# A change to a kernel

A Trainium2 kernel in raw Bass. Each change is traced through the code before it is run; then its result is given, and at the end why.

## The inputs

The reference program's inputs, by name, type and shape:

~~~text
x: float32 [4, 256, 512]
ctx_4096: float32 [4, 64, 512]
g_xattn: float32 [2]
g_ffn: float32 [2]
L0_xattn_Wq: float32 [512, 4096]
L0_xattn_bq: float32 [4096]
L0_xattn_Wkv: float32 [512, 2048]
L0_xattn_bkv: float32 [2048]
L0_xattn_Wo: float32 [4096, 512]
L0_xattn_bo: float32 [512]
L0_ffn_w_gate_up: float32 [2752, 512]
L0_ffn_w_down: float32 [512, 1376]
L1_xattn_Wq: float32 [512, 4096]
L1_xattn_Wk: float32 [512, 1024]
L1_xattn_Wv: float32 [512, 1024]
L1_xattn_Wo: float32 [4096, 512]
L1_xattn_q_norm_w: float32 [128]
L1_xattn_k_norm_w: float32 [128]
L1_ffn_base_W: float32 [512, 512]
L1_ffn_gate_W: float32 [28, 512]
L1_ffn_lora_A: float32 [28, 8, 512]
L1_ffn_lora_B: float32 [28, 512, 8]
~~~

## The kernel

This version passes the check below. Parts that the changes do not touch are left out, as marked.

~~~python
import concourse.bass as bass
from concourse import mybir
from contextlib import ExitStack
F32 = mybir.dt.float32
F32R = mybir.dt.float32r
ALU = mybir.AluOpType
ACT = mybir.ActivationFunctionType
AX = mybir.AxisListType
PART = 128
BATCH, SEQ, HID = 4, 256, 512
CTX = 64
CH = HID // PART
NT = BATCH * SEQ // PART
HD = 128
NKV = 8
GH = 4
INNER = 1376
IC = 11
# ... lines 19 to 24 left out
KVW = CH * 2 * HD
QW = GH * HID
def f(ap):
    return ap.bitcast(F32)
# ... lines 29 to 43 left out
class LayerNorm:
    def __init__(self, k, sem):
        self.k = k
        self.stats, self.mv, self.ms, self.rstd, self.xn, self.turned, self.hi_done, self.split = (
            sem("ln_" + n) for n in ("stats", "mv", "ms", "rstd", "xn", "turned", "hi", "split"))
    def dve_stats(self, dve, c, t):
        k, m = self.k, NT * c + t
        dve.bn_stats(k.ln_st[:, t, :], k.x[:, t, :]).then_inc(self.stats, 1)
        dve.wait_ge(self.stats, m + 1)
        dve.bn_aggr(k.ln_mv[:, t, :], k.ln_st[:, t, :]).then_inc(self.mv, 1)
    def pool_rstd(self, pool, c, t):
        k, m = self.k, NT * c + t
        pool.wait_ge(self.mv, m + 1)
        pool.tensor_scalar(k.ln_rs[:, t:t + 1], k.ln_mv[:, t, 1:2], LN_EPS, None, ALU.add).then_inc(self.ms, 1)
        pool.wait_ge(self.ms, m + 1)
        pool.tensor_tensor(k.ln_rs[:, t:t + 1], k.ln_rs[:, t:t + 1], k.minus_half[:, 0:1], ALU.pow).then_inc(self.rstd, 1)
    def dve_norm(self, dve, c, t):
        k, m = self.k, NT * c + t
        dve.wait_ge(self.rstd, m + 1)
        if m >= 2:
            dve.wait_ge(self.turned, m - 1)
        dve.tensor_scalar(k.xn_tok[:, t % 2, :], k.x[:, t, :], k.ln_mv[:, t, 0:1], k.ln_rs[:, t:t + 1],
                          ALU.subtract, ALU.mult).then_inc(self.xn, 1)
    def pe_turn(self, pe, c, t, bank):
        k, m = self.k, NT * c + t
        pe.wait_ge(self.xn, m + 1)
        if m >= 2:
            pe.wait_ge(self.split, m - 1)
        for i in range(CH):
            last = pe.transpose(bank[:, i * PART:(i + 1) * PART], k.xn_tok[:, t % 2, i * PART:(i + 1) * PART], k.ident[:, :])
        last.then_inc(self.turned, 1)
    def act_hi(self, act, c, t, bank):
        k, m = self.k, NT * c + t
        act.wait_ge(self.turned, m + 1)
        act.activation(k.xnT[0][:, :, t * PART:(t + 1) * PART], bank.rearrange("p (c q) -> p c q", c=CH),
                       ACT.Copy).then_inc(self.hi_done, 1)
    def dve_lo(self, dve, c, t, bank):
        k, m = self.k, NT * c + t
# ... lines 82 to 110 stand in the diff
        sem(n) for n in ("ident0", "ident", "gates", "gbo", "ctx_hi", "ctx_lo", "bo_added"))
    kv_in, q_in, o_in, kv_hi, q_hi, o_hi, kv_lo, q_lo, o_lo, bqr_hi, bqr_lo, bias_in, bqk_zero = (
        sem("a0_" + n) for n in ("kv_in", "q_in", "o_in", "kv_hi", "q_hi", "o_hi", "kv_lo", "q_lo", "o_lo",
                                 "bqr_hi", "bqr_lo", "bias_in", "bqk_zero"))
    prep_full, prep_hi, prep_free, s_full, s_max, nb_ready, p_exp, p_rec, p_ready, pt_full, pt_hi, pt_lo, o_full, x_done = (
        sem("a0_" + n) for n in ("prep_full", "prep_hi", "prep_free", "s_full", "s_max", "nb", "p_exp", "p_rec",
                                 "p_ready", "pt_full", "pt_hi", "pt_lo", "o_full", "x_done"))
# ... lines 118 to 129 left out
    s_bank, pt_bank, o_bank = [k.bank[3], k.bank[4]], k.bank[5], [k.bank[6], k.bank[7]]
    raw = {"kv": k.raw_kv, "q": k.raw_q, "o": k.raw_o}
    wts = {"kv": k.w_kv, "q": k.w_q, "o": k.w_o}
    width = {"kv": KVW, "q": QW, "o": QW}
# ... lines 134 to 144 left out
    def ln_bank(t):
        return k.bank[t % 2]
    def spread(stat):
        return stat.unsqueeze(2).to_broadcast([PART, GH, CTX])
    def sync(sp):
        sp.dma_start(k.xn_tok[:, :, :].rearrange("p a b -> p (a b)"), k.d["ctxT"]).then_inc(in_ctx, 16)
        for kind in ("kv", "q", "o"):
            sp.dma_start(raw[kind][:, :], k.d["w0" + kind][0:PART, :]).then_inc(arrived[kind], 16)
# ... lines 153 to 155 left out
        sp.dma_start(k.gate_raw[:, :], k.d["gates"].to_broadcast([PART, 4])).then_inc(in_small, 16)
        sp.dma_start(k.bo[:, :], k.d["bo"].to_broadcast([PART, HID])).then_inc(in_small, 16)
        sp.dma_start(k.normw[:, :], k.d["normw"]).then_inc(in_small, 16)
        with sp.Fori(1, NKV) as g:
            for kind in ("kv", "q", "o"):
                sp.wait_ge(lo_of[kind], g * CONV[kind])
                sp.dma_start(raw[kind][:, :], k.d["w0" + kind][bass.ts(g, PART), :]).then_inc(arrived[kind], 16)
    def gpsimd(pool):
        def lo_piece(kind, g, i):
# ... lines 165 to 168 left out
            pool.tensor_tensor(wts[kind][1][:, s], raw[kind][:, s], f(wts[kind][0][:, s]), ALU.subtract).then_inc(lo_of[kind], 1)
        def bq_rows(g):
            pool.wait_ge(bqr_hi, g + 1)
            pool.tensor_tensor(by_head(k.bq_rep[1][:, :]), k.bias[:, 0:GH].unsqueeze(2).to_broadcast([PART, GH, 32]),
                               by_head(f(k.bq_rep[0][:, :])), ALU.subtract).then_inc(bqr_lo, 1)
        def body(g, nxt):
# ... lines 175 to 199 left out
        for t in range(NT):
            pool.wait_ge(ln.xn, t + 1)
# ... lines 202 to 208 left out
    def vector(dve):
        def conv(kind, g):
# ... lines 211 to 213 left out
            dve.tensor_copy(wts[kind][0][:, :], raw[kind][:, 0:width[kind]]).then_inc(hi_of[kind], 1)
# ... lines 215 to 218 left out
        def own_lo(kind, pieces):
            dve.wait_ge(hi_of[kind], 1)
            dve.tensor_tensor(wts[kind][1][:, :], raw[kind][:, 0:width[kind]], f(wts[kind][0][:, :]),
                              ALU.subtract).then_inc(lo_of[kind], pieces)
        def prep(base, fill):
# ... lines 224 to 236 left out
            else:
                _, h, pr = fill
# ... lines 239 to 243 left out
        def x_add(g, t):
            dve.wait_ge(o_full, NT * g + t + 1)
            dve.scalar_tensor_tensor(out=k.x[:, t, :], in0=o_bank[t % 2], scalar=k.gate[:, 0:1],
                                     in1=k.x[:, t, :], op0=ALU.mult, op1=ALU.add).then_inc(x_done, 1)
        def body(g, nxt):
            base = HEAD + FILLS * g
            for s in range(NT + 3):
                n = NT * g + s
                if s >= 4:
                    x_add(g, s - 4)
                    if not nxt:
                        dve.wait_ge(x_done, n - 3)
# ... lines 256 to 267 left out
                if 2 <= s < NT + 2:
                    t = s - 2
                    dve.wait_ge(pt_hi, n - 1)
                    dve.tensor_tensor(k.pT0[1][:, t % 2, :], pt_bank[:, 0:256], f(k.pT0[0][:, t % 2, :]),
                                      ALU.subtract).then_inc(pt_lo, 1)
# ... lines 273 to 284 left out
        dve.tensor_tensor(k.ctxT[1][:, :], ctx_raw, f(k.ctxT[0][:, :]), ALU.subtract).then_inc(ctx_lo, 1)
# ... lines 286 to 315 left out
        dve.wait_ge(x_done, NT * NKV)
# ... lines 317 to 321 left out
    def scalar(act):
        def prep(base, fill):
# ... lines 324 to 335 left out
            else:
                _, h, pr = fill
# ... lines 338 to 341 left out
        def body(g, nxt):
# ... lines 343 to 377 left out
    def tensor(pe):
        def prep(base, fill, g):
# ... lines 380 to 400 left out
            else:
                _, h, pr = fill
# ... lines 403 to 407 left out
        def body(g, first, nxt):
            base = HEAD + FILLS * g
            for s in range(NT + 3):
# ... lines 411 to 434 left out
                if s >= 3:
# ... lines 436 to 441 left out
                    if not (first and t < 2):
                        pe.wait_ge(x_done, n - 4)
# ... lines 444 to 455 left out
        for t in range(NT):
            ln.pe_turn(pe, 0, t, o_bank[t % 2])
        pe.wait_ge(ln.split, NT)
        body(0, True, True)
        with pe.Fori(1, NKV - 1) as g:
            body(g, False, True)
        body(NKV - 1, False, False)
        for t in range(NT - 3, NT):
            ln.pe_turn(pe, 1, t, ln_bank(t))
    run(nc, sync, gpsimd, vector, scalar, tensor)
def ffn0_buffers(k, scope, sb, pair):
    k.raw_gu1 = sb(scope, "raw_gu1", [CH * 2 * PART])
    k.w_gu = [pair(scope, f"w_gu{n}", [CH * 2 * PART]) for n in range(2)]
# ... lines 469 to 475 stand in the diff
    dn_hi, dn_lo = sem("f0_dn_hi"), sem("f0_dn_lo")
    gu_full, tanh_done, a_done, h_done = sem("f0_gu_full"), sem("f0_tanh"), sem("f0_a"), sem("f0_h")
    h_hi, h_lo, o_full, x_done = sem("f0_h_hi"), sem("f0_h_lo"), sem("f0_o_full"), sem("f0_x_done")
    STEPS = [(half, i) for half in range(2) for i in range(IC)]
# ... lines 480 to 485 stand in the diff
        full = min(i1, IC - 1) - i0
        out = [(slice(0, PART), i0, full)]
        if i1 == IC:
            out.append((slice(0, ILAST), IC - 1, 1))
        return out
    with nc.Block() as block:
        @block.sync
        def _(sp):
            def gu(n):
                _, i = STEPS[n]
                w = CH * 2 * width(i)
                if n >= 2:
                    sp.wait_ge(gu_wlo, n - 1)
                sp.dma_start(raws[n % 2][:, 0:w], k.d["w_gu"][:, i * 1024:i * 1024 + w]).then_inc(gu_in[n % 2], 16)
            gu(0)
# ... lines 501 to 507 stand in the diff
                    sp.dma_start(dst, src).then_inc(dn_in[j], 16)
                gu(2 + j)
            for n in range(5, len(STEPS)):
                gu(n)
        @block.gpsimd
        def _(pool):
            def w_lo(n):
                w = CH * 2 * width(STEPS[n][1])
# ... lines 516 to 539 stand in the diff
                w = CH * 2 * width(STEPS[n][1])
                dve.wait_ge(gu_in[n % 2], 16 * (n // 2 + 1))
                if n >= 2:
                    dve.wait_ge(gu_full, n - 1)
                dve.tensor_copy(k.w_gu[n % 2][0][:, 0:w], raws[n % 2][:, 0:w]).then_inc(gu_whi, 1)
            def dn(j):
                raw, i0, i1 = DN[j]
                dve.wait_ge(dn_in[j], 16 * len(dn_slices(i0, i1)))
                for rows, i, n in dn_slices(i0, i1):
                    last = dve.tensor_copy(k.w_dn[0][rows, i:i + n, :],
                                           raw[rows, (i - i0) * HID:(i - i0 + n) * HID].rearrange("p (n c) -> p n c", n=n))
                last.then_inc(dn_hi, 1)
            w_hi(0)
            w_hi(1)
# ... lines 554 to 561 stand in the diff
                                         op0=ALU.add, op1=ALU.mult).then_inc(a_done, 1)
                dve.wait_ge(a_done, n + 1)
                if n >= 2:
# ... lines 565 to 577 stand in the diff
                half, i = STEPS[n]
                p = slice(0, width(i))
                act.wait_ge(h_done, n + 1)
                act.activation(k.hT[0][p, i, :], k.f_h[p, n % 2, :], ACT.Copy).then_inc(h_hi, 1)
            for n, (half, i) in enumerate(STEPS):
                p = slice(0, width(i))
# ... lines 584 to 589 stand in the diff
                w, s = width(i), n % 2
                pe.wait_ge(gu_wlo, n + 1)
                if n >= 2:
                    pe.wait_ge(h_done, n - 1)
                wg = [v[:, 0:CH * 2 * w].rearrange("p (c n) -> p c n", c=CH) for v in k.w_gu[s]]
                for j, bank in enumerate((gate_bank[s], up_bank[s])):
                    for c in range(CH):
# ... lines 597 to 608 stand in the diff
                                pe.wait_ge(h_lo, IC * half + m + 1)
# ... lines 610 to 615 stand in the diff
    k.kT = pair(scope, "kT1", [BATCH, SEQ + CTX])
    k.v = pair(scope, "v1", [BATCH, 3, HD])
    k.pT = pair(scope, "pT1", [3, GH, SEQ])
    k.oT = pair(scope, "oT1", [GH, SEQ])
    k.q_raw, k.k_raw = sb(scope, "q_raw", [2, GH * HD]), sb(scope, "k_raw", [3, HD])
    k.p1 = sb(scope, "p1", [2, GH, SEQ + CTX])
# ... lines 622 to 628 stand in the diff
        "q_in", "kv_in", "o_in", "q_whi", "kv_whi", "o_whi", "q_wlo", "kv_wlo", "o_wlo")
    kv_full, kv_hi, kv_split, cx_full, cx_hi, cx_split = sems("kv_full", "kv_hi", "kv_split", "cx_full", "cx_hi", "cx_split")
    q_full, q_copied, pv_full, pv_hi, pv_split, d_full, x_added = sems(
        "q_full", "q_copied", "pv_full", "pv_hi", "pv_split", "d_full", "x_added")
    t_full, t_hi, t_split, kt_full, kt_hi, kt_split, qt_full, qt_hi, qt_split = sems(
        "t_full", "t_hi", "t_split", "kt_full", "kt_hi", "kt_split", "qt_full", "qt_hi", "qt_split")
    ssk_ready, rk_ms, rk_ready, k_scaled, ssq_ready, rq_ms, rq_ready = sems(
        "ssk", "rk_ms", "rk", "k_scaled", "ssq", "rq_ms", "rq")
# ... lines 637 to 643 stand in the diff
    flat = {"kv": [w[:, :, :].rearrange("p a b -> p (a b)") for w in k.w_kv],
            "q": [w[:, :, :].rearrange("p a b -> p (a b)") for w in k.w_q],
            "o": [w[:, :, :].rearrange("p a b -> p (a b)") for w in k.w_o]}
    cols = {"kv": CH * 2 * HD, "q": CH * GH * HD, "o": GH * HID}
    raw = {"kv": k.raw_kv, "q": k.raw_q, "o": k.raw_o}
# ... lines 649 to 654 left out
        name = kind if kind in ("kv", "cx") else f"{kind}{j}"
        return by[(y_start(b) + order.index(name)) % 2]
# ... lines 657 to 662 stand in the diff
        tile, hp = PAIRS[j]
        return slice(tile * GH + 2 * hp, tile * GH + 2 * hp + 2)
    def loop(eng, body, tail):
        body(0, True, True)
        with eng.Fori(1, NKV - 1) as g:
            body(g, False, True)
        body(NKV - 1, False, False)
        tail(NKV * BATCH)
    with nc.Block() as block:
        @block.sync
        def _(sp):
            for kind, src in (("kv", "w1kv"), ("q", "w1q"), ("o", "w1o")):
                sp.dma_start(raw[kind][:, 0:cols[kind]], k.d[src][0:PART, :]).then_inc(arrived[kind], 16)
            with sp.Fori(1, NKV) as g:
                for kind, src in (("o", "w1o"), ("kv", "w1kv"), ("q", "w1q")):
                    sp.wait_ge(wlo[kind], g * CONV[kind])
                    sp.dma_start(raw[kind][:, 0:cols[kind]], k.d[src][bass.ts(g, PART), :]).then_inc(arrived[kind], 16)
        @block.gpsimd
        def _(pool):
            def w_lo(kind, g):
                n = cols[kind] // CONV[kind]
                pool.wait_ge(whi[kind], g + 1)
                for i in range(CONV[kind]):
                    s = slice(i * n, (i + 1) * n)
                    pool.tensor_tensor(flat[kind][1][:, s], raw[kind][:, s], f(flat[kind][0][:, s]),
                                       ALU.subtract).then_inc(wlo[kind], 1)
            def body(g, first, nxt):
                for b in range(BATCH):
                    n = BATCH * g + b
                    pool.wait_ge(ssk_ready, n + 1)
# ... lines 693 to 704 stand in the diff
            pool.memset(f(k.v[0][64:PART, :, 2, :]), 0.0)
            pool.memset(f(k.v[1][64:PART, :, 2, :]), 0.0)
            pool.memset(f(k.pT[0][64:PART, 2, :, :]), 0.0)
            pool.memset(f(k.pT[1][64:PART, 2, :, :]), 0.0).then_inc(pad_zero, 1)
            pool.wait_ge(pad_zero, 1)
            pool.memset(k.rms_eps[:, :], HD * RMS_EPS)
# ... lines 711 to 717 stand in the diff
                dve.wait_ge(arrived[kind], 16 * g + 16)
                dve.tensor_copy(flat[kind][0][:, :], raw[kind][:, 0:cols[kind]]).then_inc(whi[kind], 1)
            def t_lo(n, b, j):
                hp, kt = divmod(j, 3)
                p = slice(0, 64 if kt == 2 else PART)
                dve.wait_ge(t_hi, 6 * (n - 1) + j + 1)
                dve.tensor_tensor(k.pT[1][p, kt, 2 * hp:2 * hp + 2, :],
                                  x_bank(b, "t", j)[p, :].rearrange("p (h q) -> p h q", h=2),
                                  f(k.pT[0][p, kt, 2 * hp:2 * hp + 2, :]), ALU.subtract).then_inc(t_split, 1)
            def pv_lo(n, b, hp):
                dve.wait_ge(pv_hi, 2 * (n - 1) + hp + 1)
                dve.tensor_tensor(k.oT[1][:, 2 * hp:2 * hp + 2, :],
                                  y_bank(b, "pv", hp)[:, :].rearrange("p (h q) -> p h q", h=2),
                                  f(k.oT[0][:, 2 * hp:2 * hp + 2, :]), ALU.subtract).then_inc(pv_split, 1)
            def x_add(n, b, j):
                t = 2 * ((b - 1) % BATCH) + j
                dve.wait_ge(d_full, 2 * (n - 1) + j + 1)
                dve.scalar_tensor_tensor(out=k.x[:, t, :], in0=y_bank(b, "d", j)[:, :], scalar=k.gate[:, 1:2],
                                         in1=k.x[:, t, :], op0=ALU.mult, op1=ALU.add).then_inc(x_added, 1)
# ... lines 737 to 761 left out
            def body(g, first, nxt):
                for b in range(BATCH):
# ... lines 764 to 766 left out
                    dve.tensor_tensor(k.v[1][:, b, 0:2, :], bank[:, :, HD:2 * HD], f(k.v[0][:, b, 0:2, :]),
                                      ALU.subtract).then_inc(kv_split, 1)
                    if b % 2 == 0:
                        dve.wait_ge(cx_hi, 2 * g + b // 2 + 1)
                        for i in range(2):
                            last = dve.tensor_tensor(k.v[1][0:64, b + i, 2, :],
                                                     y_bank(b, "cx")[64 * i:64 * i + 64, HD:2 * HD],
                                                     f(k.v[0][0:64, b + i, 2, :]), ALU.subtract)
                        last.then_inc(cx_split, 1)
                    nk = 3 if b % 2 == 0 else 2
                    for i in range(nk):
# ... lines 778 to 783 stand in the diff
                    dve.wait_ge(rk_ready, n + 1)
                    for i in range(nk):
# ... lines 786 to 791 left out
                    q_squares(n, b, 1)
                    if prev:
# ... lines 794 to 799 stand in the diff
                                                    in1=f(k.kT[0][:, b, 0:SEQ]), op0=ALU.mult, op1=ALU.subtract)
                    if b % 2 == 0:
                        last = dve.scalar_tensor_tensor(
                            out=k.kT[1][:, b:b + 2, SEQ:KEYS], in0=bank[:, SEQ:SEQ + 128].rearrange("p (b k) -> p b k", b=2),
                            scalar=k.qkw[:, 0:1], in1=f(k.kT[0][:, b:b + 2, SEQ:KEYS]), op0=ALU.mult, op1=ALU.subtract)
                    last.then_inc(kt_split, 1)
                    for tile in range(2):
                        dve.wait_ge(qt_hi, 2 * n + tile + 1)
                        dve.tensor_tensor(k.qT[1][:, tile, :, :],
                                          x_bank(b, "q", tile)[:, :].rearrange("p (h q) -> p h q", h=GH),
                                          f(k.qT[0][:, tile, :, :]), ALU.subtract).then_inc(qt_split, 1)
                        if prev and tile == 0:
                            pv_lo(n, b, 1)
                    if b == BATCH - 1 and nxt:
                        w_hi("kv", g + 1)
                    row_max(n, 0)
                    row_max(n, 1)
# ... lines 817 to 822 stand in the diff
                    scale_p(n, 1)
                    if prev:
                        x_add(n, b, 1)
                    row_max(n, 3)
                    scale_p(n, 2)
                    scale_p(n, 3)
# ... lines 829 to 841 stand in the diff
            loop(dve, body, tail)
        @block.scalar
        def _(act):
            def t_evac(n, b, j):
                hp, kt = divmod(j, 3)
                p = slice(0, 64 if kt == 2 else PART)
# ... lines 848 to 854 left out
            def body(g, first, nxt):
                for b in range(BATCH):
# ... lines 857 to 892 left out
                    for j, (tile, hp) in enumerate(PAIRS):
                        act.wait_ge(nb_ready, 4 * n + j + 1)
                        for h in (2 * hp, 2 * hp + 1):
                            i = tile * GH + h
                            last = act.activation(k.p1[:, tile, h, :], s_pair(j)[:, h % 2, :], ACT.Exp,
# ... lines 898 to 908 stand in the diff
        def _(pe):
            def turn(n, b, j, alone=False):
# ... lines 911 to 917 stand in the diff
                elif j == 3 or alone and j == 2:
                    pe.wait_ge(t_split, 6 * (n - 1) + j - 1)
                rows = 64 if kt == 2 else PART
                for hh in range(2):
                    for tile in range(2):
                        last = pe.transpose(x_bank(b, "t", j)[0:rows, (2 * hh + tile) * PART:(2 * hh + tile + 1) * PART],
                                            k.p1[:, tile, 2 * hp + hh, kt * PART:kt * PART + rows], k.ident[:, :])
                last.then_inc(t_full, 1)
            def p_v(n, b, hp, alone=False):
                pb = (b - 1) % BATCH
# ... lines 928 to 940 left out
            def scores(n, b, j):
# ... lines 942 to 944 left out
                if hp == 0:
                    pe.wait_ge(qt_split, 2 * n + tile + 1)
# ... lines 947 to 952 left out
            def body(g, first, nxt):
                for b in range(BATCH):
# ... lines 955 to 958 left out
                    if deep:
                        pe.wait_ge(x_added, 2 * (n - 2) + 1)
# ... lines 961 to 967 left out
                    if deep:
                        pe.wait_ge(x_added, 2 * (n - 2) + 2)
# ... lines 970 to 1001 left out
                    for tile in range(2):
# ... lines 1003 to 1005 left out
                        elif prev:
# ... lines 1007 to 1011 left out
                        if prev and tile == 0:
# ... lines 1013 to 1018 stand in the diff
                        out(n, b, 0)
# ... lines 1020 to 1023 left out
            def tail(n):
                for j in range(6):
                    turn(n, 0, j, alone=True)
# ... lines 1027 to 1034 stand in the diff
    k.w_base, k.w_ag, k.w_b = pair(scope, "w_base", [CH, HID]), pair(scope, "w_ag", [CH, 256]), pair(scope, "w_b", [2, HID])
    k.ag = sb(scope, "ag", [2, 256])
# ... lines 1037 to 1042 left out
def ffn1_phase(nc, k, sem):
    def sems(*names):
        return [sem("f1_" + n) for n in names]
    w_in, b_in, ag_in, base_hi, ag_hi, b_hi, w_lo, pad = sems("w_in", "b_in", "ag_in", "base_hi", "ag_hi", "b_hi", "w_lo", "pad")
    ag_full, ag_out, o_full, t_full, t_hi, t_lo, x_done, stored = sems(
# ... lines 1048 to 1050 left out
    o_bank, ag_bank, t_bank = k.bank[0:3], k.bank[3:5], k.bank[5:7]
    with nc.Block() as block:
        @block.sync
        def _(sp):
            sp.dma_start(k.raw_kv[:, 0:CH * (LR + NEXP)], k.d["w_ag"]).then_inc(ag_in, 16)
            sp.dma_start(k.raw_q[:, :], k.d["w_base"]).then_inc(w_in, 16)
            sp.dma_start(k.raw_o[:, 0:HID], k.d["w_b"][0:PART, :]).then_inc(b_in, 16)
            sp.dma_start(k.raw_o[0:R1, HID:2 * HID], k.d["w_b"][PART:LR, :]).then_inc(b_in, 16)
            for t in range(NT):
                sp.wait_ge(x_done, t + 1)
                sp.dma_start(k.out[t * PART:(t + 1) * PART, :], k.x[:, t, :]).then_inc(stored, 16)
            sp.wait_ge(stored, 16 * NT)
# ... lines 1063 to 1065 left out
        def _(pool):
            pool.iota(k.iota_i[:, :], pattern=[[1, NEXP]], base=0, channel_multiplier=0).then_inc(iota_i, 1)
            for w in k.w_ag:
                last = pool.memset(f(w[:, :, LR + NEXP:256]), 0.0)
            last.then_inc(pad, 1)
            pool.wait_ge(ag_hi, 1)
            pool.tensor_tensor(k.w_ag[1][:, :, 0:LR + NEXP], raw_ag, f(k.w_ag[0][:, :, 0:LR + NEXP]),
                               ALU.subtract).then_inc(w_lo, 1)
            pool.wait_ge(base_hi, 1)
            pool.tensor_tensor(k.w_base[1][:, :, :], raw_base, f(k.w_base[0][:, :, :]), ALU.subtract).then_inc(w_lo, 1)
            pool.wait_ge(b_hi, 1)
            pool.tensor_tensor(k.w_b[1][:, 0, :], k.raw_o[:, 0:HID], f(k.w_b[0][:, 0, :]), ALU.subtract)
            pool.tensor_tensor(k.w_b[1][0:R1, 1, :], k.raw_o[0:R1, HID:2 * HID], f(k.w_b[0][0:R1, 1, :]),
                               ALU.subtract).then_inc(w_lo, 1)
        @block.vector
        def _(dve):
# ... lines 1082 to 1092 left out
            dve.tensor_copy(k.w_b[0][0:R1, 1, :], k.raw_o[0:R1, HID:2 * HID]).then_inc(b_hi, 1)
            dve.wait_ge(iota_i, 1)
            link(dve.tensor_copy(k.iota[:, :], k.iota_i[:, :]))
            for s in range(NT + 2):
# ... lines 1097 to 1120 left out
                if 1 <= s <= NT:
# ... lines 1122 to 1124 left out
                    dve.tensor_tensor(k.hgT[1][0:R1, u, 1, :], t_bank[u][0:R1, PART:2 * PART],
                                      f(k.hgT[0][0:R1, u, 1, :]), ALU.subtract).then_inc(t_lo, 1)
                if s >= 2:
                    t = s - 2
                    dve.wait_ge(o_full, t + 1)
                    dve.scalar_tensor_tensor(out=k.x[:, t, :], in0=o_bank[t % 3][:, :], scalar=k.gate[:, 3:4],
                                             in1=k.x[:, t, :], op0=ALU.mult, op1=ALU.add).then_inc(x_done, 1)
        @block.scalar
        def _(act):
            for s in range(NT + 1):
                if s < NT:
                    act.wait_ge(ag_full, s + 1)
                    if s >= 2:
                        act.wait_ge(hg_done, s - 1)
                    act.activation(k.ag[:, s % 2, :], ag_bank[s % 2][:, 0:256], ACT.Copy).then_inc(ag_out, 1)
                    act.wait_ge(t_gap, s + 1)
                    act.activation(k.eg[:, s % 2, :], k.gap[:, s % 2, :], ACT.Exp).then_inc(exp_done, 1)
                if s >= 1:
                    u = (s - 1) % 2
                    act.wait_ge(t_full, s)
                    act.activation(k.hgT[0][:, u, 0, :], t_bank[u][:, 0:PART], ACT.Copy)
                    act.activation(k.hgT[0][0:R1, u, 1, :], t_bank[u][0:R1, PART:2 * PART], ACT.Copy).then_inc(t_hi, 1)
        @block.tensor
        def _(pe):
            pe.wait_ge(pad, 1)
            for s in range(NT + 2):
                if s < NT:
                    tok = slice(s * PART, (s + 1) * PART)
                    if s == 0:
                        pe.wait_ge(w_lo, 1)
                    if s >= 2:
                        pe.wait_ge(ag_out, s - 1)
                    for c in range(CH):
                        last = mm3(pe, ag_bank[s % 2][:, 0:256], [w[:, c, tok] for w in k.xnT],
                                   [w[:, c, :] for w in k.w_ag], c == 0, c == CH - 1)
                    last.then_inc(ag_full, 1)
                    if s == 0:
                        pe.wait_ge(w_lo, 2)
                    if s >= 3:
                        pe.wait_ge(x_done, s - 2)
                    for c in range(CH):
                        mm3(pe, o_bank[s % 3][:, :], [w[:, c, tok] for w in k.xnT], [w[:, c, :] for w in k.w_base],
                            c == 0, False)
                if 1 <= s <= NT:
                    u = (s - 1) % 2
                    pe.wait_ge(hg_done, s)
                    if s >= 3:
                        pe.wait_ge(t_lo, s - 2)
                    pe.transpose(t_bank[u][:, 0:PART], k.hg[:, u, 0:PART], k.ident[:, :])
                    pe.transpose(t_bank[u][0:R1, PART:2 * PART], k.hg[:, u, PART:LR], k.ident[:, :]).then_inc(t_full, 1)
                if s >= 2:
                    t = s - 2
                    if s == 2:
                        pe.wait_ge(w_lo, 3)
                    pe.wait_ge(t_lo, t + 1)
                    mm3(pe, o_bank[t % 3][:, :], [w[:, t % 2, 0, :] for w in k.hgT], [w[:, 0, :] for w in k.w_b], False, False)
                    mm3(pe, o_bank[t % 3][:, :], [w[0:R1, t % 2, 1, :] for w in k.hgT],
                        [w[0:R1, 1, :] for w in k.w_b], False, True).then_inc(o_full, 1)
def build(nc, d, out, phases=("attn0", "ffn0", "attn1", "ffn1")):
    k = Kernel()
    k.d = d
    with ExitStack() as stack:
        def sem(name):
# ... lines 1188 to 1203 left out
        k.bank = [k.psum[:, n * 512:(n + 1) * 512] for n in range(8)]
# ... lines 1205 to 1207 left out
        ln = LayerNorm(k, sem)
        if "attn0" in phases:
            with ExitStack() as scope:
                k.bo, k.gbo = sb(scope, "bo", [HID]), sb(scope, "gbo", [HID])
# ... lines 1212 to 1214 left out
                k.bqk = sb(scope, "bqk", [BATCH, GH, CTX], F32R)
                k.kvT = pair(scope, "kvT0", [2, BATCH * CTX])
                k.WK = pair(scope, "WK", [CH, BATCH, GH, CTX])
                k.VW = pair(scope, "VW", [GH // 2, BATCH, HID])
                k.p0 = sb(scope, "p0", [4, GH * CTX])
                k.mx0, k.nb0, k.sum0 = (sb(scope, n, [2, GH]) for n in ("mx0", "nb0", "sum0"))
                k.rinv0 = sb(scope, "rinv0", [4, GH])
                k.pT0 = pair(scope, "pT0", [2, 2 * PART])
                attn0_phase(nc, k, sem, ln)
# ... lines 1224 to 1237 stand in the diff
                return
        done = sem("out_done")
        with nc.Block() as block:
            @block.sync
            def _(sp):
                sp.dma_start(out.rearrange("(t p) c -> p t c", p=PART), k.x[:, :, :]).then_inc(done, 16)
                sp.wait_ge(done, 16)
def layouts(inputs):
# ... lines 1246 to 1255 left out
    half = NKV * HD
    biases = np.concatenate([a["L0_xattn_bq"].reshape(NKV, GH, HD).transpose(0, 2, 1),
                             bkv.reshape(2, NKV, HD).transpose(1, 2, 0)], 2).reshape(NKV * HD, GH + 2)
    gu = a["L0_ffn_w_gate_up"]
# ... lines 1260 to 1297 left out
~~~

## The check

Each version is built for the chip and then run in the instruction-level simulator with its race detector on. The run must end, and the outputs must be finite and agree with the reference within bounds. A version can fail by a data race, a semaphore race, a deadlock, NaN or inf, wrong values, a read of memory that it has not written, or a refusal by the build. The simulator fills memory that was never written with NaN and refuses most reads of bytes that still belong to an earlier tile.

## Change 1, to the kernel above

~~~diff
--- before.py
+++ after.py
@@ -82,29 +82,6 @@
         dve.wait_ge(self.hi_done, m + 1)
         dve.tensor_tensor(k.xnT[1][:, :, t * PART:(t + 1) * PART], bank.rearrange("p (c q) -> p c q", c=CH),
                           f(k.xnT[0][:, :, t * PART:(t + 1) * PART]), ALU.subtract).then_inc(self.split, 1)
-def ln_phase(nc, k, ln, c):
-    with nc.Block() as block:
-        @block.vector
-        def _(dve):
-            for t in range(NT):
-                ln.dve_stats(dve, c, t)
-            for t in range(NT):
-                ln.dve_norm(dve, c, t)
-                if t >= 1:
-                    ln.dve_lo(dve, c, t - 1, k.bank[(t - 1) % 4])
-            ln.dve_lo(dve, c, NT - 1, k.bank[(NT - 1) % 4])
-        @block.gpsimd
-        def _(pool):
-            for t in range(NT):
-                ln.pool_rstd(pool, c, t)
-        @block.tensor
-        def _(pe):
-            for t in range(NT):
-                ln.pe_turn(pe, c, t, k.bank[t % 4])
-        @block.scalar
-        def _(act):
-            for t in range(NT):
-                ln.act_hi(act, c, t, k.bank[t % 4])
 def attn0_phase(nc, k, sem, ln):
     in_ctx, in_x, in_small = sem("in_ctx"), [sem(f"in_x{t}") for t in range(4)], sem("in_small")
     ident0, ident, gates, gbo_done, ctx_hi, ctx_lo, bo_added = (
@@ -469,7 +446,7 @@
     k.w_dn = pair(scope, "w_dn", [IC, HID])
     k.hT = pair(scope, "hT", [IC, 512])
     k.f_tanh, k.f_a, k.f_h = (sb(scope, n, [2, 512]) for n in ("f_tanh", "f_a", "f_h"))
-def ffn0_phase(nc, k, sem):
+def ffn0_phase(nc, k, sem, ln):
     gu_in = [sem(f"f0_gu_in{n}") for n in range(2)]
     gu_whi, gu_wlo = sem("f0_gu_whi"), sem("f0_gu_wlo")
     dn_in = [sem(f"f0_dn_in{n}") for n in range(3)]
@@ -480,6 +457,8 @@
     raws = [k.raw_kv, k.raw_gu1]
     DN = [(k.raw_q, 0, 4), (k.raw_o, 4, 8), (k.raw_q, 8, 11)]
     gate_bank, up_bank, o_bank = [k.bank[0], k.bank[2]], [k.bank[1], k.bank[3]], k.bank[4:8]
+    def ln_bank(j):
+        return k.bank[j]
     def width(i):
         return ILAST if i == IC - 1 else PART
     def dn_slices(i0, i1):
@@ -501,7 +480,7 @@
             gu(1)
             for j, (raw, i0, i1) in enumerate(DN):
                 if j == 2:
-                    sp.wait_ge(dn_lo, 1)
+                    sp.wait_ge(dn_lo, 4)
                 for rows, i, n in dn_slices(i0, i1):
                     src = k.d["w_down"][i * PART:i * PART + rows.stop * n, :].rearrange("(n p) c -> p n c", n=n)
                     dst = raw[rows, (i - i0) * HID:(i - i0 + n) * HID].rearrange("p (n c) -> p n c", n=n)
@@ -516,24 +495,28 @@
                 pool.wait_ge(gu_whi, n + 1)
                 pool.tensor_tensor(k.w_gu[n % 2][1][:, 0:w], raws[n % 2][:, 0:w], f(k.w_gu[n % 2][0][:, 0:w]),
                                    ALU.subtract).then_inc(gu_wlo, 1)
-            def dn(j):
-                raw, i0, i1 = DN[j]
+            def dn(i):
+                j, p = i // 4, slice(0, width(i))
+                raw, i0, _ = DN[j]
                 pool.wait_ge(dn_hi, j + 1)
-                for rows, i, n in dn_slices(i0, i1):
-                    last = pool.tensor_tensor(k.w_dn[1][rows, i:i + n, :],
-                                              raw[rows, (i - i0) * HID:(i - i0 + n) * HID].rearrange("p (n c) -> p n c", n=n),
-                                              f(k.w_dn[0][rows, i:i + n, :]), ALU.subtract)
-                last.then_inc(dn_lo, 1)
+                pool.tensor_tensor(k.w_dn[1][p, i, :], raw[p, (i - i0) * HID:(i - i0 + 1) * HID],
+                                   f(k.w_dn[0][p, i, :]), ALU.subtract).then_inc(dn_lo, 1)
             w_lo(0)
             w_lo(1)
             for n, (half, i) in enumerate(STEPS):
                 if n + 2 < len(STEPS):
                     w_lo(n + 2)
-                if n in (1, 3, 5):
-                    dn(n // 2)
+                if n < IC - 1:
+                    dn(n)
+                if n == IC - 2:
+                    dn(IC - 1)
                 p = slice(0, width(i))
                 pool.wait_ge(h_hi, n + 1)
                 pool.tensor_tensor(k.hT[1][p, i, :], k.f_h[p, n % 2, :], f(k.hT[0][p, i, :]), ALU.subtract).then_inc(h_lo, 1)
+                if IC + 1 <= n < IC + 5:
+                    ln.pool_rstd(pool, 2, n - IC - 1)
+            for t in range(4, NT):
+                ln.pool_rstd(pool, 2, t)
         @block.vector
         def _(dve):
             def w_hi(n):
@@ -554,8 +537,8 @@
             for n, (half, i) in enumerate(STEPS):
                 if n + 2 < len(STEPS):
                     w_hi(n + 2)
-                if n in (1, 3, 5):
-                    dn(n // 2)
+                if n in (0, 2, 6):
+                    dn({0: 0, 2: 1, 6: 2}[n])
                 p, s = slice(0, width(i)), n % 2
                 dve.wait_ge(tanh_done, n + 1)
                 dve.scalar_tensor_tensor(out=k.f_a[p, s, :], in0=k.f_tanh[p, s, :], scalar=1.0, in1=gate_bank[s][p, :],
@@ -565,13 +548,25 @@
                     dve.wait_ge(h_lo, n - 1)
                 dve.scalar_tensor_tensor(out=k.f_h[p, s, :], in0=k.f_a[p, s, :], scalar=0.5, in1=up_bank[s][p, :],
                                          op0=ALU.mult, op1=ALU.mult).then_inc(h_done, 1)
+                if IC + 1 <= n < IC + 5:
+                    ln.dve_stats(dve, 2, n - IC - 1)
+                if IC + 2 <= n < IC + 6:
+                    ln.dve_norm(dve, 2, n - IC - 2)
+                if IC + 3 <= n < IC + 7:
+                    ln.dve_lo(dve, 2, n - IC - 3, o_bank[n - IC - 3])
                 if i == IC - 1:
                     for j in range(4):
                         dve.wait_ge(o_full, 4 * half + j + 1)
                         t = 4 * half + j
                         dve.scalar_tensor_tensor(out=k.x[:, t, :], in0=o_bank[j][:, :], scalar=k.gate[:, 2:3],
                                                  in1=k.x[:, t, :], op0=ALU.mult, op1=ALU.add).then_inc(x_done, 1)
-            dve.wait_ge(x_done, 8)
+                        dve.wait_ge(x_done, t + 1)
+                        if half == 1:
+                            ln.dve_stats(dve, 2, t)
+                            ln.dve_norm(dve, 2, t)
+                            if j >= 1:
+                                ln.dve_lo(dve, 2, t - 1, ln_bank(j - 1))
+            ln.dve_lo(dve, 2, NT - 1, ln_bank(3))
         @block.scalar
         def _(act):
             def hi(n):
@@ -584,6 +579,10 @@
                 act.wait_ge(gu_full, n + 1)
                 act.activation(k.f_tanh[p, n % 2, :], gate_bank[n % 2][p, :], ACT.Tanh, scale=0.5).then_inc(tanh_done, 1)
                 hi(n)
+                if IC + 3 <= n < IC + 7:
+                    ln.act_hi(act, 2, n - IC - 3, o_bank[n - IC - 3])
+            for j in range(4):
+                ln.act_hi(act, 2, 4 + j, ln_bank(j))
         @block.tensor
         def _(pe):
             for n, (half, i) in enumerate(STEPS):
@@ -597,12 +596,14 @@
                         last = mm3(pe, bank[0:w, :], [v[:, c, j * w:(j + 1) * w] for v in wg],
                                    [v[:, c, half * 512:(half + 1) * 512] for v in k.xnT], c == 0, c == CH - 1)
                 last.then_inc(gu_full, 1)
+                if IC + 3 <= n < IC + 7:
+                    ln.pe_turn(pe, 2, n - IC - 3, o_bank[n - IC - 3])
                 if i == IC - 1:
                     if half == 0:
-                        pe.wait_ge(dn_lo, len(DN))
+                        pe.wait_ge(dn_lo, IC)
                     for j in range(4):
                         if half == 1:
-                            pe.wait_ge(x_done, j + 1)
+                            pe.wait_ge(ln.split, 2 * NT + j + 1)
                         for m in range(IC):
                             p = slice(0, width(m))
                             if j == 0:
@@ -610,6 +611,11 @@
                             last = mm3(pe, o_bank[j][:, :], [v[p, m, j * PART:(j + 1) * PART] for v in k.hT],
                                        [v[p, m, :] for v in k.w_dn], m == 0, m == IC - 1)
                         last.then_inc(o_full, 1)
+                        if half == 1 and j >= 1:
+                            if j == 1:
+                                pe.wait_ge(h_done, len(STEPS))
+                            ln.pe_turn(pe, 2, 3 + j, ln_bank(j - 1))
+            ln.pe_turn(pe, 2, NT - 1, ln_bank(3))
 def attn1_buffers(k, scope, sb, pair):
     k.w_q, k.w_kv, k.w_o = pair(scope, "w1q", [CH, GH * HD]), pair(scope, "w1kv", [CH, 2 * HD]), pair(scope, "w1o", [GH, HID])
     k.qT = pair(scope, "qT1", [2, GH, PART])
@@ -622,7 +628,7 @@
     k.dump, k.rms_eps = sb(scope, "dump", [2 * GH + 3, HD]), sb(scope, "rms_eps", [2 * GH])
     k.ssk, k.rk = sb(scope, "ssk", [3]), sb(scope, "rk", [3])
     k.ssq, k.rq, k.mx, k.nb, k.rs, k.rinv = (sb(scope, n, [2 * GH]) for n in ("ssq", "rq", "mx", "nb", "rs", "rinv"))
-def attn1_phase(nc, k, sem):
+def attn1_phase(nc, k, sem, ln):
     def sems(*names):
         return [sem("a1_" + n) for n in names]
     q_in, kv_in, o_in, q_whi, kv_whi, o_whi, q_wlo, kv_wlo, o_wlo = sems(
@@ -637,7 +643,7 @@
     s_full, mx_ready, nb_ready, exp_done, rinv_ready, p_scaled, pad_zero = sems(
         "s_full", "mx", "nb", "exp", "rinv", "p_scaled", "pad_zero")
     CONV = {"kv": 2, "q": 4, "o": 4}
-    KEYS = SEQ + CTX
+    KEYS, UNITS = SEQ + CTX, NKV * BATCH
     bx, by = k.bank[4:6], k.bank[6:8]
     PAIRS = [(0, 0), (0, 1), (1, 0), (1, 1)]
     ctx4 = [w[:, :].rearrange("p (c n) -> p c n", c=CH) for w in k.ctxT]
@@ -657,6 +663,8 @@
     def x_bank(b, kind, j=0):
         at = {"t": j, "k": 6, "q": 7 + j}[kind]
         return bx[(9 * b + at) % 2]
+    def ln_bank(b, i):
+        return bx[(9 * b + 1 + i) % 2] if b < BATCH else bx[i]
     def s_pair(j):
         return k.psum[:, (j % 2) * 1024:(j % 2) * 1024 + 1024].rearrange("p (h n) -> p h n", h=2)[:, :, 0:KEYS]
     def stat(j):
@@ -693,12 +701,15 @@
                     pool.tensor_tensor(k.rk[:, :], k.ssk[:, :], k.rms_eps[:, 0:3], ALU.add).then_inc(rk_ms, 1)
                     pool.wait_ge(rk_ms, n + 1)
                     pool.tensor_tensor(k.rk[:, :], k.rk[:, :], k.minus_half[:, 0:3], ALU.pow).then_inc(rk_ready, 1)
+                    if not nxt and b >= 2:
+                        ln.pool_rstd(pool, 3, 2 * b - 4)
+                        ln.pool_rstd(pool, 3, 2 * b - 3)
+                    if b == 1:
+                        w_lo("o", g)
                     pool.wait_ge(ssq_ready, n + 1)
                     pool.tensor_tensor(k.rq[:, :], k.ssq[:, :], k.rms_eps[:, :], ALU.add).then_inc(rq_ms, 1)
                     pool.wait_ge(rq_ms, n + 1)
                     pool.tensor_tensor(k.rq[:, :], k.rq[:, :], k.minus_half[:, 0:8], ALU.pow).then_inc(rq_ready, 1)
-                    if b == 0:
-                        w_lo("o", g)
                     if b == BATCH - 1 and nxt:
                         w_lo("kv", g + 1)
                         w_lo("q", g + 1)
@@ -711,7 +722,7 @@
             pool.memset(k.ssk[:, :], 1.0).then_inc(pad_zero, 1)
             w_lo("kv", 0)
             w_lo("q", 0)
-            loop(pool, body, lambda n: None)
+            loop(pool, body, lambda n: [ln.pool_rstd(pool, 3, t) for t in range(4, NT)])
         @block.vector
         def _(dve):
             def w_hi(kind, g):
@@ -778,6 +789,9 @@
                         last = dve.tensor_tensor_reduce(k.dump[:, 2 * GH + i, :], k.k_raw[:, i, :], k.k_raw[:, i, :], 1.0, 0.0,
                                                         ALU.mult, ALU.add, k.ssk[:, i:i + 1])
                     last.then_inc(ssk_ready, 1)
+                    if not nxt and b >= 2:
+                        ln.dve_stats(dve, 3, 2 * b - 4)
+                        ln.dve_stats(dve, 3, 2 * b - 3)
                     if prev:
                         t_lo(n, b, 0)
                         t_lo(n, b, 1)
@@ -794,6 +808,9 @@
                         t_lo(n, b, 4)
                         t_lo(n, b, 5)
                         pv_lo(n, b, 0)
+                    if not nxt and b >= 2:
+                        ln.dve_norm(dve, 3, 2 * b - 4)
+                        ln.dve_norm(dve, 3, 2 * b - 3)
                     dve.wait_ge(kt_hi, n + 1)
                     bank = x_bank(b, "k")
                     last = dve.scalar_tensor_tensor(out=k.kT[1][:, b, 0:SEQ], in0=bank[:, 0:SEQ], scalar=k.qkw[:, 0:1],
@@ -817,6 +834,9 @@
                     scale_p(n, 0)
                     if prev:
                         x_add(n, b, 0)
+                    if not nxt and b >= 2:
+                        ln.dve_lo(dve, 3, 2 * b - 4, ln_bank(b, 0))
+                        ln.dve_lo(dve, 3, 2 * b - 3, ln_bank(b, 1))
                     row_max(n, 2)
                     if b == BATCH - 1 and nxt:
                         w_hi("q", g + 1)
@@ -829,13 +849,24 @@
                     if b == 0:
                         w_hi("o", g)
             def tail(n):
+                ln.dve_stats(dve, 3, 4)
+                ln.dve_stats(dve, 3, 5)
                 for j in range(6):
                     t_lo(n, 0, j)
+                ln.dve_norm(dve, 3, 4)
+                ln.dve_norm(dve, 3, 5)
                 for hp in range(2):
                     pv_lo(n, 0, hp)
+                for i in range(2):
+                    ln.dve_lo(dve, 3, 4 + i, ln_bank(4, i))
                 for j in range(2):
                     x_add(n, 0, j)
-                dve.wait_ge(x_added, 2 * n)
+                    dve.wait_ge(x_added, 2 * (n - 1) + j + 1)
+                    ln.dve_stats(dve, 3, 6 + j)
+                for j in range(2):
+                    ln.dve_norm(dve, 3, 6 + j)
+                for j in range(2):
+                    ln.dve_lo(dve, 3, 6 + j, ln_bank(4, j))
             dve.wait_ge(pad_zero, 2)
             w_hi("kv", 0)
             w_hi("q", 0)
@@ -898,11 +929,16 @@
                                                   bias=k.nb[:, i:i + 1], scale=k.rq[:, i:i + 1],
                                                   accum_out=k.rs[:, i:i + 1])
                         last.then_inc(exp_done, 1)
+                        if j == 1 and not nxt and b >= 2:
+                            ln.act_hi(act, 3, 2 * b - 4, ln_bank(b, 0))
+                            ln.act_hi(act, 3, 2 * b - 3, ln_bank(b, 1))
             def tail(n):
                 for j in range(6):
                     t_evac(n, 0, j)
                 for hp in range(2):
                     pv_evac(n, 0, hp)
+                for t in range(4, NT):
+                    ln.act_hi(act, 3, t, ln_bank(4, t % 2))
             act.wait_ge(pad_zero, 2)
             loop(act, body, tail)
         @block.tensor
@@ -911,7 +947,9 @@
                 hp, kt = divmod(j, 3)
                 if kt == 0:
                     pe.wait_ge(p_scaled, 4 * (n - 1) + 3 + hp)
-                if j < 2:
+                if isinstance(n, int) and n >= UNITS - 1 and j < 2:
+                    pe.wait_ge(ln.split, NT * 3 + 2 * (n - UNITS + 1) + j + 1)
+                elif j < 2:
                     pe.wait_ge(qt_split, 2 * n - 1 + j)
                 elif j == 4:
                     pe.wait_ge(t_split, 6 * (n - 1) + 4)
@@ -1013,6 +1051,10 @@
                             p_v(n, b, 1)
                     scores(n, b, 0)
                     scores(n, b, 1)
+                    if not nxt and b >= 2:
+                        pe.wait_ge(qt_split, 2 * n + 2)
+                        ln.pe_turn(pe, 3, 2 * b - 4, ln_bank(b, 0))
+                        ln.pe_turn(pe, 3, 2 * b - 3, ln_bank(b, 1))
                     if prev:
                         if b == 1:
                             pe.wait_ge(o_wlo, CONV["o"] * (g + 1))
@@ -1027,8 +1069,12 @@
                 pe.wait_ge(x_added, 2 * (n - 1))
                 for hp in range(2):
                     p_v(n, 0, hp, alone=True)
+                for i in range(2):
+                    ln.pe_turn(pe, 3, 4 + i, ln_bank(4, i))
                 for j in range(2):
                     out(n, 0, j)
+                for i in range(2):
+                    ln.pe_turn(pe, 3, 6 + i, ln_bank(4, i))
             pe.wait_ge(pad_zero, 2)
             loop(pe, body, tail)
 def ffn1_buffers(k, scope, sb, pair):
@@ -1224,14 +1270,12 @@
         if "ffn0" in phases:
             with ExitStack() as scope:
                 ffn0_buffers(k, scope, sb, pair)
-                ffn0_phase(nc, k, sem)
+                ffn0_phase(nc, k, sem, ln)
         if "attn1" in phases:
-            ln_phase(nc, k, ln, 2)
             with ExitStack() as scope:
                 attn1_buffers(k, scope, sb, pair)
-                attn1_phase(nc, k, sem)
+                attn1_phase(nc, k, sem, ln)
         if "ffn1" in phases:
-            ln_phase(nc, k, ln, 3)
             with ExitStack() as scope:
                 ffn1_buffers(k, scope, sb, pair)
                 ffn1_phase(nc, k, sem)
~~~

### Trace

1. Hunks in order.
 - `ln_phase` is removed, with its block boundaries.
 - `ffn0_phase` gains `ln`, and a local `ln_bank(j)` gives banks 0..3.
 - SP: the wait before the third down-weight load goes from `dn_lo` 1 to 4.
 - Pool: `dn` works per 128-row piece i, with `dn_lo` counting to 11; calls move to steps 0..9; `pool_rstd(2, t)` is added.
 - DVE: `dn` moves to steps 0, 2, 6; stats, norm and lo for c=2 are added, and the final wait changes.
 - ACT: `act_hi` for c=2 is added.
 - PE: `pe_turn` into `o_bank` (4..7) and then banks 0..3; waits on `dn_lo` 11, `ln.split` 17..20, `h_done` 22.
 - attn1: `UNITS`, `ln_bank(b, i)` over `bx`; c=3 stats, rstd, norm, turn, hi and lo in the last group and tail; `w_lo("o")` moves from b=0 to b=1; `turn` waits on `ln.split`.
 - `build` passes `ln` on and drops both `ln_phase` calls.

2. Does the new half-1 norm overwrite `xnT` that matmuls still need? Half 1 (steps 11..21) reads columns `half * 512:(half + 1) * 512`, so 512..1023. Tiles 0..3 write columns 0..511, last read at step 10. `act_hi` waits for `turned`, raised by a PE transpose issued at step 14 or later, and the Trainium skill's page "TensorE: Matmul & The Clock Gate" states that matmuls complete in program order. Tiles 4..7 are turned after all the gate/up matmuls of step 21. No clobber.

3. Are `o_bank` and banks 0..3 free when turned into? Tile 0 at step 14 goes to bank 4. Its `pe.wait_ge(self.xn, m + 1)` is 17, raised by `dve_norm(0)` at DVE step 13, after DVE waited on `x_done` for tile 0 in step 10, so the old read of bank 4 has ended. Half 1's down matmul into bank 4+j waits `ln.split` 17+j, after the last read by `dve_lo`. Tile 4 goes to bank 0 behind `h_done` 22, the last DVE read of gate/up; the tanh read comes earlier in that chain. Both uses are ordered.

4. Can the c=2 chain stall? Tile 0: stats at DVE step 12, rstd at Pool step 12, norm at DVE 13, turn at PE 14, hi at ACT 14, lo at DVE 14. `act_hi` follows `hi(14)`, which needs `h_done` 15, raised earlier in DVE step 14. Tile 2's norm at step 15 needs `turned` 17, from PE step 14. At the end, norm of tile 6 (j=2) needs `turned` 21: PE turns tile 4 after the j=1 down matmuls, on `xn` 21 from DVE j=0. Tile 6's turn needs `split` 21 from DVE j=1. This chain goes forward.

5. The down-weight stream. SP, by hand: gu(0), gu(1); j=0 loads `raw_q`, then `gu(2 + j)` is gu(2); j=1 loads `raw_o`, then gu(3); j=2 first executes `sp.wait_ge(dn_lo, 4)`, then loads `raw_q`, then gu(4); gu(5) onward follow. So gu(4) sits behind `dn_lo` 4 on the same queue. The value 4 is the right one for the buffer: pieces 0..3 all read `raw_q`. The question is whether Pool can reach 4 without gu(4).

6. Pool, by hand. Ahead of the loop: `w_lo(0)`, `w_lo(1)`. The order in a step is `w_lo(n + 2)`, then `dn(n)`, then the `h_hi` wait and the h subtract.
 - n=0: `w_lo(2)`, `dn(0)`: `dn_lo` = 1.
 - n=1: `w_lo(3)`, `dn(1)`: `dn_lo` = 2.
 - n=2: `w_lo(4)` comes first, with `pool.wait_ge(gu_whi, n + 1)`, that is `gu_whi` 5. `dn(2)` and `dn(3)` (step 3) are behind it.

7. Who raises `gu_whi` to 5? Only `w_hi(4)` on DVE, at step 2 through `w_hi(n + 2)`. It waits `dve.wait_ge(gu_in[n % 2], 16 * (n // 2 + 1))`: `gu_in[0]` at 48. That semaphore gets 16 each from gu(0), gu(2) and gu(4), so it stands at 32 until gu(4) is issued. The SP queue holds gu(4) behind `dn_lo` 4, and `dn_lo` stands at 2.

8. Could anything break the ring? `dn_lo` is incremented only in Pool's `dn`, once per piece, and the old code's several pieces per increment are gone. Pool cannot step past `w_lo(4)`, because the wait is an instruction on its own stream, issued before `dn(2)`. DVE's `dn(0)` at step 0 raises `dn_hi` but not `dn_lo`; `dn(1)` at DVE step 2 comes after `w_hi(4)`, and does not help either. In the old code Pool step 1 did `dn(0)` and raised `dn_lo` to 1, exactly what SP waited for, before `w_lo(4)`. Now SP waits on Pool (4 against 2), Pool waits on DVE (`gu_whi` 5 against 4), and DVE waits on SP's gu(4). The ring depends on no timing.

9. The remaining places, briefly. The per-piece Pool operand `raw[p, (i - i0) * HID:(i - i0 + 1) * HID]` is SBUF with 512 columns on both sides; the last piece uses ILAST rows, as the DVE copy wrote. Pool touches no PSUM in the added lines. In attn1, `turn` with n = 31 or 32 waits `ln.split` 24 + 2(n-31) + j + 1, so 25..28, matching the two tiles of b=3 and of the tail's predecessor; several lines around the banks are left out. `w_lo("o")` at b=1 is before PE's `o_wlo` wait at b=1 in program terms. attn1 is reached only after ffn0's block ends, so nothing there can be met sooner.

10. Weighing: no unordered access was found in the first part of ffn0, and the added operands look legal. Steps 5 to 8 give a cycle among SP, Pool and DVE at step 2 of ffn0, on every schedule. The forecast is a deadlock: SP waiting for `dn_lo` 4, Pool for `gu_whi` 5, DVE for `gu_in[0]` 48, with PE and ACT starved after them.

Verdict before the run: it deadlocks (chance of passing: 2 in 100).

### Result

The version deadlocked.

~~~text
DeadlockException: Deadlock detected!
simulate(): machine quiescent with 29 timeline(s) still parked — deadlock:
  core 0 I-2535: parked on SemWait { wait: SyncWait { sync_type: semaphore, id: 156, ant_name: Some("f0_dn_lo"), wait_mode: sem_ge_imm, wait_value: Some(4), wait_reg: None }, receive_overhead_ns: 0 }
  core 0 I-2592: parked on SemWait { wait: SyncWait { sync_type: semaphore, id: 150, ant_name: Some("f0_gu_whi"), wait_mode: sem_ge_imm, wait_value: Some(5), wait_reg: None }, receive_overhead_ns: 35 }
  core 0 I-2740: parked on SemWait { wait: SyncWait { sync_type: semaphore, id: 148, ant_name: Some("f0_gu_in0"), wait_mode: sem_ge_imm, wait_value: Some(48), wait_reg: None }, receive_overhead_ns: 11 }
[cut]
~~~

## Trying a fix

Steps 5 to 8 found it: `f0_dn_lo` 4 is SP's wait, `f0_gu_whi` 5 Pool's, `f0_gu_in0` 48 DVE's; the message is cut there. Both gu(4) and gu(5) must precede SP's wait, since Pool runs `w_lo(5)` before `dn(3)`, which supplies 4.

~~~diff
--- before.py
+++ after.py
@@ -481,4 +481,6 @@
             for j, (raw, i0, i1) in enumerate(DN):
                 if j == 2:
+                    gu(4)
+                    gu(5)
                     sp.wait_ge(dn_lo, 4)
                 for rows, i, n in dn_slices(i0, i1):
@@ -486,6 +488,7 @@
                     dst = raw[rows, (i - i0) * HID:(i - i0 + n) * HID].rearrange("p (n c) -> p n c", n=n)
                     sp.dma_start(dst, src).then_inc(dn_in[j], 16)
-                gu(2 + j)
-            for n in range(5, len(STEPS)):
+                if j < 2:
+                    gu(2 + j)
+            for n in range(6, len(STEPS)):
                 gu(n)
         @block.gpsimd
~~~

gu(4) and gu(5) need `gu_wlo` 3 and 4, raised by Pool in steps 0 and 1, so Pool reaches `dn(3)` and SP's wait for 4 clears. gu(6) is first needed by `w_lo(6)`, after `dn(3)`; the third load precedes DVE's `dn(2)` in step 6. The wait still guards `raw_q`. The remaining risk is a second fault in the normalisation added to ffn0 or attn1, where the left-out bank and wait lines cannot be recounted. Chance of passing: 84 in 100.

The patched version passed the check.

The pass confirms that the ring is gone with `dn_lo` 4 kept; it was not run on a chip, and no hunk was tested alone. The patch cures the fault and gives up nothing of the change. "gu(6) is first needed by `w_lo(6)`" is false: DVE's `w_hi(6)` needs it first. That gu(4) and gu(5) "must precede SP's wait" holds only for Pool's order as it stands: by the code, `dn(2)` and `dn(3)` ahead of `w_lo(4)` would break the ring too, which was not run.

## Why change 1 failed

Instructions queued behind an unmet wait cannot help to satisfy it, directly or through another engine; the rule follows from the order of each engine's own instruction stream. Before the change SP asked for a single increment of `dn_lo`, and Pool gave it in step 1, where no load behind SP's wait was needed. A chip would hang too: the Trainium skill's "Debugging Trainium Hangs" names unsatisfiable semaphore waits as a cause.

The trace in hindsight. The forecast was right, and steps 5 to 8 decided it. The message prints the three thresholds; the values reached follow from the code.

Step 9 is false in one place: the splits "25..28, matching the two tiles of b=3 and of the tail's predecessor". For `n` 31 the values 25 and 26 come from tiles 0 and 1, split at `b` 2; for `n` 32 the values 27 and 28 come from tiles 2 and 3, split at `b` 3.

Step 9 leaves the attn1 banks open because lines are left out. The failing run stopped in ffn0 and does not settle them; the patched version's pass does so only for the simulator. No second fault showed.

To carry over. When a wait is moved, its threshold is raised or its producer is rearranged, count how many of the awaited increments can be reached without any instruction queued behind that wait, directly or through another engine.
